# Reservoir recurrence, quantized feed-forward, adaptive RMS norm and multi-head attention

A Trainium2 kernel in raw Bass, and a series of changes to it. Each change is traced through the code, then its result is given.

One block holds a program per engine, ordered only by semaphores; `TS` and `J` are both 4 (a group's gathers add 256 to `q_gathered`), so a group `n` covers four time steps of four stages each, 16 slots in all. `run_groups` unrolls groups 0 to 2, loops to `G - 2` with `Fori`, then unrolls the tail, and inside a group the recurrence runs beside the up projection of the previous group, the down projection of the one before and the attention inputs of the one before that. In the recurrence the tensor engine couples the tanh state through `W_c` into `ic`, the vector engine forms the cubic and the new state, and `pool` prepares the linear parts `lin3a`, `lin4a` and `p_a` through the scratch buffers `pl[0]` to `pl[3]`, counting 15 instructions per step in `pool_rec`. `sp` gathers clipped states into `q_tok` and stores `x1` and `v_tok`; `at` turns a level and a count into a wait value, and `hold` makes its waits and then increments `passed`. After the groups the attention runs over pairs of batch rows and the result is stored.

## The inputs

The reference program's inputs, by name, type and shape:

~~~text
x: float32 [32, 64, 512]
cond_2048: float32 [32, 512]
L0_cond_coupling: float32 [512, 512]
L0_cond_bias: float32 [512]
L0_ffn_w1: float32 [2048, 512]
L0_ffn_w2: float32 [512, 2048]
L1_cond_W_emb: float32 [512, 1024]
L1_cond_b_emb: float32 [1024]
L1_cond_g_norm: float32 [512]
L1_cond_W_qkv: float32 [512, 1536]
L1_cond_g_q: float32 [32]
L1_cond_g_k: float32 [32]
L1_cond_W_out: float32 [512, 512]
L1_ffn_weight: bfloat16 [512, 512]
L1_ffn_bias: bfloat16 [512]
~~~

## The kernel

This version passes the check below. Parts that the changes do not touch are left out, as marked.

~~~python
import concourse.bass as bass
from concourse import mybir
from contextlib import ExitStack
def linear_terms(h, eps, beta, rates):
    def add(*terms):
        out = {}
        for k, d in terms:
            for name, v in d.items():
                out[name] = out.get(name, 0.0) + k * v
        return out
    q = [{"q": 1.0}] + [{f"z{s}": rates[s - 2]} for s in (2, 3, 4)]
    p = [{"p": 1.0}]
    for s in range(3):
        step = rates[s] * eps
        p.append(add((1.0, p[0]), (step, q[s]), (-step * beta, p[s])))
    p_next = add((-1 / 3, p[0]), (1 / 3, p[1]), (2 / 3, p[2]), (1 / 3, p[3]),
                 (rates[3] * eps, q[3]), (-rates[3] * eps * beta, p[3]))
    rest1 = add((-1.0, p[0]))
    rest2 = add((1 / rates[1], q[0]), (-1.0, p[1]))
    rest3 = add((1 / rates[2], q[0]), (-1.0, p[2]))
    rest4 = add((-1 / 3, q[0]), (1 / 3, q[1]), (2 / 3, q[2]), (-rates[3], p[3]))
    return rest1, rest2, rest3, rest4, p_next
def reservoir_ffn_attention_kernel(nc, x, cond, cond_T, coupling_T, bias, w1_T, w2_T, W_emb, b_emb, g_norm,
                                   W_qkv, g_q, g_k, W_out, wf_T, bf, out):
    f32, bf16, f8 = mybir.dt.float32, mybir.dt.bfloat16, mybir.dt.float8e4
    ALU, ACT, AX = mybir.AluOpType, mybir.ActivationFunctionType, mybir.AxisListType.X
    B, T, N = x.shape
    F = w1_T.shape[1]
    P = 128
    J = P // B
    NJ = N // J
    KC = N // P
    FC = F // P
    TS = P // B
    G = T // TS
    STAGES = 4
    SLOTS = TS * STAGES
    D = g_q.shape[0]
    HEADS = N // D
    HR = P // D
    PAIRS = B // 2
    H, EPSILON, ALPHA, BETA, CLAMP = 0.01, 0.08, 0.7, 0.8, 20.0
    SHIFT = ALPHA / BETA
    RATE = [H / 2, H / 2, H, H / 6]
    LIN1, LIN2, LIN3, LIN4, PNEXT = linear_terms(H, EPSILON, BETA, RATE)
    LIFT = [1 + 1 / RATE[0], 1.0, 1.0, 1 + 1 / (3 * RATE[3])]
    IN_SCALE = [1.0, RATE[0], RATE[1], RATE[2]]
    ROUND = 12582912.0
    ROOT_N, ROOT_F = float(N) ** 0.5, float(F) ** 0.5
    x1_dram = nc.dram_tensor("x1_dram", [B, T, N], f32, kind="Internal").ap()
    v_dram = nc.dram_tensor("v_dram", [B, T, N], f32, kind="Internal").ap()
    ctx = ExitStack()
    with ctx:
        def sb(name, shape, dt=f32):
            return ctx.enter_context(nc.sbuf_tensor(name, shape, dt))
        def sem(name):
            return ctx.enter_context(nc.semaphore(name))
        W_c = sb("W_c", [P, KC, N])
        big = sb("big", [P, 16384])
        QT = big[:, 0:8192].rearrange("p (c b t) -> p c b t", c=KC, b=B)
        KT = big[:, 8192:16384].rearrange("p (c b t) -> p c b t", c=KC, b=B)
# ... lines 62 to 118 left out
        PT = at_rest[:, 0:1024].rearrange("p (g t) -> p g t", t=P)
# ... lines 120 to 127 left out
        PS = ctx.enter_context(nc.psum_tensor("PS", [P, 8, 512], f32))
# ... lines 129 to 148 left out
        S = {n: sem(n) for n in names}
        def at(n, level, per, c):
            return n * per + (c - level * per)
        def wait(eng, name, value):
            if isinstance(value, int) and value <= 0:
                return
            eng.wait_ge(S[name], value)
        def hold(eng, *pairs):
            for name, value in pairs:
                wait(eng, name, value)
            eng.sem_inc(S["passed"], 1)
        block = ctx.enter_context(nc.Block())
        def run_groups(eng, group):
            for n in range(3):
                group(n, n)
            with eng.Fori(3, G - 1) as i:
                group(i, 3)
            for n in range(G - 1, G + 3):
                group(n, n)
        def parts(kind):
            return kind < G, kind == G - 1, 1 <= kind <= G, 2 <= kind <= G + 1, 3 <= kind <= G + 2
        def step_of(n, t):
            return n * TS + t
        def slot_of(n, s):
            return n * SLOTS + s
        def load_pair(sp, a, m):
            for w, src in enumerate((QT, KT)):
                sp.dma_start(qk_pair[m][:, w, :, :].rearrange("p c (b t) -> p c b t", b=2),
                             src[:, :, bass.ds(a * 2, 2), :]).then_inc(S[f"pair_loaded{m}"], 16)
            for e in range(2):
                for b in range(2):
                    sp.dma_start(v_pair[m][T * e:T * e + T, b, :, :],
                                 v_dram[bass.ds(a * 2 + b, 1), :, :].rearrange(
                                     "o t (c e f) -> (o t) c e f", e=2, f=P)[:, :, e, :]
                                 ).then_inc(S[f"pair_loaded{m}"], 16)
# ... lines 184 to 186 left out
        def _(sp):
# ... lines 188 to 197 left out
                         w1_T.rearrange("(c p) n -> p c n", p=P)).then_inc(S["ld_w1"], 16)
            sp.dma_start(w2_raw.rearrange("p (c n) -> p c n", c=FC),
                         w2_T.rearrange("(c p) n -> p c n", p=P)).then_inc(S["ld_w2"], 16)
            sp.dma_start(h[:, 0:P].rearrange("p (c b) -> p c b", c=KC),
                         cond_T.rearrange("(c p) b -> p c b", p=P)).then_inc(S["ld_cond"], 16)
            sp.dma_start(qk_sq[:, :, :].rearrange("p a n -> p (a n)"), b_emb.partition_broadcast(P)).then_inc(S["ld_bemb"], 16)
            sp.dma_start(y_q[:, :], g_norm.partition_broadcast(P)).then_inc(S["ld_gnorm"], 16)
            sp.dma_start(W_x[:, :, :], W_qkv.rearrange("(c p) n -> p c n", p=P)).then_inc(S["ld_wqkv"], 16)
            for r in range(HR):
                sp.dma_start(gain_q[D * r:D * r + D, :], g_q.unsqueeze(1)).then_inc(S["ld_gains"], 16)
                sp.dma_start(gain_k[D * r:D * r + D, :], g_k.unsqueeze(1)).then_inc(S["ld_gains"], 16)
            sp.dma_start(wf_raw[:, :, :], wf_T.rearrange("(c p) n -> p c n", p=P)).then_inc(S["ld_wf"], 16)
            sp.dma_start(bf_all[:, :], bf.partition_broadcast(P)).then_inc(S["ld_bf"], 16)
            wait(sp, "w_ready", 1)
            sp.dma_start(w1_raw.rearrange("p (c n) -> p c n", c=KC)[:, :, 0:2 * N],
                         W_emb.rearrange("(c p) n -> p c n", p=P)).then_inc(S["ld_emb"], 16)
            def group(n, kind):
                rec, last, up, down, att = parts(kind)
                if rec and not last:
                    hold(sp, ("drive_ready", n + 1))
                    for j in range(J):
                        sp.dma_start(drive_raw[B * j:B * j + B, :, :],
                                     x[:, bass.ds(n * TS + TS, TS), NJ * j:NJ * j + NJ]).then_inc(S["drive_loaded"], 16)
                if down:
                    hold(sp, ("x1_ready", at(n, 2, 1, 0)))
                    for t in range(TS):
                        sp.dma_start(x_tok[B * t:B * t + B, :],
                                     x[:, bass.ds(n * TS + (t - 2 * TS), 1), :].rearrange("b t d -> (b t) d")
                                     ).then_inc(S["x_loaded"], 16)
                def gather(t):
                    hold(sp, ("q_clipped", step_of(n, t + 1)))
                    for j in range(J):
                        sp.dma_start(q_tok[B * t:B * t + B, NJ * j:NJ * j + NJ],
                                     q_ring[B * j:B * j + B, t, :]).then_inc(S["q_gathered"], 16)
                if att:
                    hold(sp, ("v_ready", at(n, 3, 1, 1)))
                    for t in range(TS):
                        sp.dma_start(v_dram[:, bass.ds(n * TS + (t - 3 * TS), 1), :].rearrange("b t d -> (b t) d"),
                                     v_tok[B * t:B * t + B, :]).then_inc(S["v_stored"], 16)
                if rec:
                    hold(sp, ("q_rounded", at(n, 1, 1, 1)), ("q_absmax", at(n, 1, 1, 1)))
                    gather(0)
                if down:
                    hold(sp, ("x1_ready", at(n, 2, 1, 1)))
                    for t in range(TS):
                        sp.dma_start(x1_dram[:, bass.ds(n * TS + (t - 2 * TS), 1), :].rearrange("b t d -> (b t) d"),
                                     x1[B * t:B * t + B, :]).then_inc(S["x1_stored"], 16)
                if rec:
                    for t in range(1, TS):
                        gather(t)
            run_groups(sp, group)
            wait(sp, "ic_ready", G * SLOTS)
            sp.dma_start(W_o[:, :, :], W_out.rearrange("(c p) n -> p c n", p=P)).then_inc(S["ld_wout"], 16)
            sp.wait_ge(S["qkT_done"], 2 * G)
            sp.wait_ge(S["v_stored"], 16 * TS * G)
            for m in range(2):
                load_pair(sp, m, m)
            with sp.Fori(0, PAIRS // 2 - 1) as i:
                for m in range(2):
                    hold(sp, ("o_ps", i * 2 + (m + 1)))
                    load_pair(sp, i * 2 + (m + 2), m)
            sp.wait_ge(S["x1_stored"], 16 * TS * G)
            def load_x1(a, m):
                sp.dma_start(x1_in[m][:, :], x1_rows[bass.ds(a, 1), :, :].rearrange("a p n -> (a p) n")
                             ).then_inc(S[f"x1_loaded{m}"], 16)
            def store_out(a, m):
                hold(sp, ("f_done", a + 1))
                sp.dma_start(out_rows[bass.ds(a, 1), :, :].rearrange("a p n -> (a p) n"),
                             y_out[m][:, :]).then_inc(S[f"stored{m}"], 16)
            for m in range(2):
                load_x1(m, m)
            with sp.Fori(0, PAIRS // 2 - 1) as i:
                for m in range(2):
                    store_out(i * 2 + m, m)
                    load_x1(i * 2 + (m + 2), m)
            for m in range(2):
                store_out(PAIRS - 2 + m, m)
            for m in range(2):
                sp.wait_ge(S[f"stored{m}"], 16 * (PAIRS // 2))
        @block.gpsimd
        def _(pool):
            nc.gpsimd.memset(ident[:, :], 0.0).then_inc(S["consts_zero"], 1)
            nc.gpsimd.memset(ident_b[:, :], 0.0).then_inc(S["consts_zero"], 1)
            nc.gpsimd.memset(ones[:, :], 1.0).then_inc(S["consts_ready"], 1)
            nc.gpsimd.memset(half[:, :], 0.5).then_inc(S["consts_ready"], 1)
            nc.gpsimd.memset(minus_half[:, :], -0.5).then_inc(S["consts_ready"], 1)
            nc.gpsimd.memset(round_c[:, :], ROUND).then_inc(S["consts_ready"], 1)
            pool.wait_ge(S["consts_zero"], 2)
            for m in (ident, ident_b):
                nc.gpsimd.affine_select(out=m[:, :], in_=m[:, :], compare_op=ALU.not_equal, fill=1.0, base=0,
                                        pattern=[[-1, P]], channel_multiplier=1).then_inc(S["consts_ready"], 1)
            pool.wait_ge(S["ld_bias"], 16 * J)
            nc.gpsimd.tensor_scalar(bias_N[:, :], bias_N[:, :], -SHIFT, None, ALU.add).then_inc(S["bias_shifted"], 1)
            pool.wait_ge(S["bias_shifted"], 1)
            pool.wait_ge(S["consts_ready"], 6)
            def add_bias():
                nc.gpsimd.tensor_tensor(drive[:, :, :], drive_raw[:, :, :],
                                        bias_N[:, :].unsqueeze(1).broadcast_to([P, TS, NJ]),
                                        ALU.add).then_inc(S["drive_ready"], 1)
            pool.wait_ge(S["drive_loaded"], 16 * J)
            add_bias()
            OPS = 15
            def group(n, kind):
                rec, last, up, down, att = parts(kind)
                for s in range(SLOTS):
                    t, stage = divmod(s, STAGES)
                    q = q_ring[:, (t - 1) % TS, :]
                    done = n * (OPS * TS) + t * OPS
                    def op(ins):
                        ins.then_inc(S["pool_rec"], 1)
                    def times(dst, src, k):
                        op(nc.gpsimd.tensor_scalar(dst[:, :], src, float(k), 0.0, ALU.mult, ALU.add))
                    def plus(dst, a, b):
                        return nc.gpsimd.tensor_tensor(dst[:, :], a[:, :], b[:, :], ALU.add)
                    if up and s == 3:
                        wait(pool, "q_sumsq", at(n, 1, 1, 1))
                        wait(pool, "q_scale", at(n, 1, 6, 0))
                        nc.gpsimd.tensor_tensor(norm_q, ss_q, half[:, :], ALU.pow).then_inc(S["q_norm"], 1)
                    if up and s == 13:
                        wait(pool, "h_total", at(n, 1, 2, 1))
                        wait(pool, "h_scale", at(n, 1, 6, 0))
                        nc.gpsimd.tensor_tensor(norm_h, sst_h, half[:, :], ALU.pow).then_inc(S["h_norm"], 1)
                    if down and s == 9:
                        hold(pool, ("x1_sumsq", at(n, 2, 1, 1)))
                        nc.gpsimd.tensor_scalar(var_x, ss_x, 1.0 / N, 1e-6, ALU.mult, ALU.add).then_inc(S["x1_var"], 1)
                        wait(pool, "x1_var", at(n, 2, 1, 1))
                        wait(pool, "x2_scaled", at(n, 2, 1, 0))
                        nc.gpsimd.tensor_tensor(rms_x, var_x, minus_half[:, 0:1], ALU.pow).then_inc(S["x1_rms"], 1)
                    if rec and stage == 0:
                        if kind == 0 and s == 0:
                            pool.wait_ge(S["ld_state"], 32 * J)
                        hold(pool, ("q_clipped", step_of(n, t)), ("p_ready", step_of(n, t + 1)), ("drive_ready", n + 1),
                             ("p_a_ready", step_of(n, t)))
                        times(pl[0], p_st[:, :], LIN3["p"])
                        times(pl[1], q, LIN3["q"])
                        wait(pool, "pool_rec", done + 1)
                        op(nc.gpsimd.tensor_tensor(pl[2][:, :], pl[0][:, :], drive[:, t, :], ALU.add))
                        wait(pool, "pool_rec", done + 3)
                        plus(lin3a, pl[2], pl[1]).then_inc(S["lin3a_ready"], 1)
                    if rec and stage == 1:
                        hold(pool, ("lin3a_ready", step_of(n, t + 1)), ("state_ready", slot_of(n, s)))
                        times(pl[0], drive[:, t, :], RATE[3])
                        times(pl[1], p_st[:, :], LIN4["p"])
                        times(pl[2], q, LIN4["q"])
                        times(pl[3], z[2][:, :], LIN4["z2"])
                        wait(pool, "pool_rec", done + 5)
                        op(plus(pl[0], pl[0], pl[1]))
                        wait(pool, "pool_rec", done + 7)
                        op(plus(pl[2], pl[2], pl[3]))
                        wait(pool, "pool_rec", done + 9)
                        plus(lin4a, pl[0], pl[2]).then_inc(S["lin4a_ready"], 1)
                    if rec and stage == 2:
                        hold(pool, ("lin4a_ready", step_of(n, t + 1)), ("state_ready", slot_of(n, s)))
                        times(pl[0], p_st[:, :], PNEXT["p"])
                        times(pl[1], q, PNEXT["q"])
                        times(pl[2], z[2][:, :], PNEXT["z2"])
                        times(pl[3], z[3][:, :], PNEXT["z3"])
                        wait(pool, "pool_rec", done + 11)
                        op(plus(pl[0], pl[0], pl[1]))
                        wait(pool, "pool_rec", done + 13)
                        op(plus(pl[2], pl[2], pl[3]))
                        wait(pool, "pool_rec", done + 15)
                        plus(p_a, pl[0], pl[2]).then_inc(S["p_a_ready"], 1)
                    if rec and not last and s == SLOTS - 1:
                        wait(pool, "drive_loaded", n * (16 * J) + 32 * J)
                        wait(pool, "v2_ready", step_of(n, TS))
                        add_bias()
                    if att and s in (7, 11):
                        w = 0 if s == 7 else 1
                        hs = slice(HEADS * w, HEADS * w + HEADS)
                        hold(pool, ("qk_sumsq", at(n, 3, 2, w + 1)))
                        nc.gpsimd.tensor_scalar(var_qk[:, hs], ss_qk[:, hs], 1.0 / D, 1e-6, ALU.mult,
                                                ALU.add).then_inc(S["qk_var"], 1)
                        wait(pool, "qk_var", at(n, 3, 2, w + 1))
                        wait(pool, "qk_normed", at(n, 3, 2, 0))
                        nc.gpsimd.tensor_tensor(rms_qk[:, hs], var_qk[:, hs], minus_half[:, :], ALU.pow
                                                ).then_inc(S["qk_rms"], 1)
            run_groups(pool, group)
        @block.scalar
        def _(act):
            act.wait_ge(S["qT_ready"], 1)
            nc.scalar.activation(tanhT[:, :], qT[:, :], ACT.Tanh).then_inc(S["tanh_ready"], 1)
            act.wait_ge(S["ld_w1"], 16)
            nc.scalar.activation(w_view[:, 0:8192], w1_raw, ACT.Abs, accum_out=wsum[:, 0:1]).then_inc(S["wabs"], 1)
            act.wait_ge(S["w_factor"], 2)
            act.wait_ge(S["consts_ready"], 6)
            act.wait_ge(S["wabs"], 2)
            for k, w in enumerate((w1_raw, w2_raw)):
                nc.scalar.activation(w, w, ACT.Identity, scale=wscale[:, k:k + 1], bias=round_c[:, :]
                                     ).then_inc(S["w_scaled"], 1)
            act.wait_ge(S["ada_step"], 3)
            act.wait_ge(S["w_ready"], 2)
            act.wait_ge(S["gains_ready"], 1)
            def group(n, kind):
                rec, last, up, down, att = parts(kind)
                def round_h(level, c):
                    wait(act, "h_scale", at(n, level, 6, 6))
                    hc = h[:, N * c:N * c + N]
                    nc.scalar.activation(hc, hc, ACT.Identity, scale=k_h[4], bias=round_c[:, :]
                                         ).then_inc(S["h_rounded"], 1)
                def gelu(c):
                    wait(act, "up_ready", at(n, 1, 4, c + 1))
                    wait(act, "h_quant", at(n, 1, 2, 0))
                    nc.scalar.activation(h[:, N * c:N * c + N], ps_up[c % 2], ACT.Gelu, scale=k_q[5]
                                         ).then_inc(S["gelu_done"], 1)
                def square_h(c):
                    wait(act, "gelu_done", at(n, 1, 4, c + 1))
                    wait(act, "h_sumsq", at(n, 1, 4, c))
                    wait(act, "h_total", at(n, 1, 2, 0))
                    nc.scalar.activation(junk_h[:, :], h[:, N * c:N * c + N], ACT.Square, accum_out=ss_h[:, c:c + 1]
                                         ).then_inc(S["h_sumsq"], 1)
                for s in range(SLOTS):
# ... lines 410 to 423 left out
                    if att and s == 4:
                        wait(act, "qkv_ready", at(n, 3, 3, 3))
                        wait(act, "v_stored", at(n, 3, 64, 0))
                        nc.scalar.activation(v_tok[:, :], ps_qkv[2], ACT.Copy).then_inc(S["v_ready"], 1)
                    if up and s == 5:
                        wait(act, "q_scale", at(n, 1, 6, 6))
                        wait(act, "q_quant", at(n, 1, 1, 0))
                        nc.scalar.activation(y_q[:, :], q_tok[:, :], ACT.Identity, scale=k_q[4], bias=round_c[:, :]
                                             ).then_inc(S["q_rounded"], 1)
                    if down and s == 8:
                        wait(act, "x1_ready", at(n, 2, 1, 1))
                        wait(act, "x1_sumsq", at(n, 2, 1, 0))
                        wait(act, "x1_var", at(n, 2, 1, 0))
                        nc.scalar.activation(junk_x[:, :], x1[:, :], ACT.Square, accum_out=ss_x
                                             ).then_inc(S["x1_sumsq"], 1)
                    if up and 8 <= s <= 11:
                        gelu(s - 8)
# ... lines 441 to 452 left out
                    if rec and not (last and s == SLOTS - 1):
                        wait(act, "qT_ready", slot_of(n, s + 2))
                        nc.scalar.activation(tanhT[:, :], qT[:, :], ACT.Tanh,
                                             scale=RATE[s % STAGES] if s % STAGES < 3 else 1.0
# ... lines 457 to 478 left out
        def _(dve):
            dve.wait_ge(S["ld_state"], 32 * J)
            nc.vector.transpose(qT[:, :], q_ring[:, TS - 1, :]).then_inc(S["qT_ready"], 1)
            nc.vector.tensor_scalar(p_st[:, :], p_raw[:, :], -SHIFT, None, ALU.add).then_inc(S["p_ready"], 1)
            dve.wait_ge(S["p_ready"], 1)
            dve.wait_ge(S["drive_ready"], 1)
            def drives(t):
                nc.vector.scalar_tensor_tensor(out=v1[:, :], in0=p_st[:, :], scalar=LIN1["p"], in1=drive[:, t, :],
                                               op0=ALU.mult, op1=ALU.add).then_inc(S["v1_ready"], 1)
                nc.vector.scalar_tensor_tensor(out=v2[:, :], in0=p_st[:, :], scalar=LIN2["p"], in1=drive[:, t, :],
                                               op0=ALU.mult, op1=ALU.add).then_inc(S["v2_ready"], 1)
            drives(0)
            dve.wait_ge(S["ld_w2"], 16)
# ... lines 492 to 497 left out
            for k, (w, to) in enumerate(((w1_raw, w_view[:, 0:8192]), (w2_raw, w_view[:, 8192:16384]))):
                dve.wait_ge(S["w_scaled"], k + 1)
                nc.vector.tensor_scalar(w, w, -ROUND, 1.0, ALU.add, ALU.min).then_inc(S["w_clipped"], 1)
                dve.wait_ge(S["w_clipped"], k + 1)
                nc.vector.tensor_scalar(to, w, -1.0, None, ALU.max).then_inc(S["w_ready"], 1)
            dve.wait_ge(S["ld_cond"], 16)
            nc.vector.tensor_copy(cond4.rearrange("p (c t b) -> p c t b", c=KC, t=TS),
# ... lines 505 to 512 left out
            nc.vector.scalar_tensor_tensor(out=ada_scale[:, :], in0=ada_scale[:, :], scalar=1.0, in1=y_q[:, :],
                                           op0=ALU.add, op1=ALU.mult).then_inc(S["ada_step"], 1)
            dve.wait_ge(S["ld_gains"], 32 * HR)
            nc.vector.tensor_scalar(gain_q[:, :], gain_q[:, :], float(D) ** -0.5, None, ALU.mult).then_inc(S["gains_ready"], 1)
            dve.wait_ge(S["ld_wf"], 16)
            nc.vector.tensor_reduce(wf_max, wf_raw[:, :, :].rearrange("p c n -> p (c n)"), AX, ALU.max,
# ... lines 519 to 521 left out
            dve.wait_ge(S["wf_ps"], 2)
            nc.vector.tensor_scalar(wf_max, PS[:, 2, 0:1], 1e-6, None, ALU.max).then_inc(S["wf_step"], 1)
            dve.wait_ge(S["wf_step"], 3)
            nc.vector.reciprocal(wf_scale, wf_max).then_inc(S["wf_step"], 1)
            dve.wait_ge(S["wf_step"], 4)
            nc.vector.tensor_scalar(wf_q[:, :, :], wf_raw[:, :, :], wf_scale, None, ALU.mult, saturate=False).then_inc(S["wf_step"], 1)
            def scales(name, k, mx, norm, root, mean, base):
                nc.vector.tensor_scalar(k[0], norm, 1e-12, 1.0 / root, ALU.max, ALU.mult).then_inc(S[name], 1)
                wait(dve, name, base + 1)
                nc.vector.reciprocal(k[1], k[0]).then_inc(S[name], 1)
                wait(dve, name, base + 2)
                nc.vector.tensor_scalar(k[2], mx, k[1], 1e-5, ALU.mult, ALU.max).then_inc(S[name], 1)
                wait(dve, name, base + 3)
                nc.vector.reciprocal(k[3], k[2]).then_inc(S[name], 1)
                nc.vector.tensor_scalar(k[5], k[2], 1.0 / 127, mean, ALU.mult, ALU.mult).then_inc(S[name], 1)
                wait(dve, name, base + 4)
                nc.vector.tensor_scalar(k[4], k[3], 127.0, k[1], ALU.mult, ALU.mult).then_inc(S[name], 1)
            def group(n, kind):
                rec, last, up, down, att = parts(kind)
                def clip_q(to, count):
                    nc.vector.tensor_scalar(q_ring[:, to, :], q_raw[:, :], CLAMP, -CLAMP, ALU.min, ALU.max
                                            ).then_inc(S["q_clipped"], 1)
                    wait(dve, "q_clipped", count)
                def recurrence(s):
                    t, stage = divmod(s, STAGES)
# ... lines 547 to 553 left out
                    nc.vector.scalar_tensor_tensor(out=sq[:, :], in0=cur, scalar=-k * k / 3, in1=cur,
                                                   op0=ALU.mult, op1=ALU.mult).then_inc(S["square_ready"], 1)
                    if stage == 0:
                        wait(dve, "v2_ready", step + 1)
                        nc.vector.scalar_tensor_tensor(out=lin2[:, :], in0=cur, scalar=LIN2["q"], in1=v2[:, :],
                                                       op0=ALU.mult, op1=ALU.add).then_inc(S["lin2_ready"], 1)
                    elif stage == 1:
                        wait(dve, "lin3a_ready", step + 1)
                        nc.vector.scalar_tensor_tensor(out=lin3[:, :], in0=cur, scalar=LIN3["z2"], in1=lin3a[:, :],
                                                       op0=ALU.mult, op1=ALU.add).then_inc(S["lin3_ready"], 1)
                    elif stage == 2:
                        wait(dve, "lin4a_ready", step + 1)
                        nc.vector.scalar_tensor_tensor(out=lin4[:, :], in0=cur, scalar=LIN4["z3"], in1=lin4a[:, :],
                                                       op0=ALU.mult, op1=ALU.add).then_inc(S["lin4_ready"], 1)
                    elif not (last and t == TS - 1):
                        wait(dve, "p_a_ready", step + 1)
                        nc.vector.scalar_tensor_tensor(out=p_raw[:, :], in0=cur, scalar=PNEXT["z4"], in1=p_a[:, :],
                                                       op0=ALU.mult, op1=ALU.add).then_inc(S["p_rawed"], 1)
                    wait(dve, "square_ready", slot_of(n, s + 1))
                    nc.vector.scalar_tensor_tensor(out=cubic[:, :], in0=sq[:, :], scalar=LIFT[stage], in1=cur,
                                                   op0=ALU.add, op1=ALU.mult).then_inc(S["cubic_ready"], 1)
                    if stage == 3 and not (last and t == TS - 1):
                        wait(dve, "p_rawed", step + 1)
                        nc.vector.tensor_scalar(p_st[:, :], p_raw[:, :], CLAMP - SHIFT, -CLAMP - SHIFT, ALU.min, ALU.max
                                                ).then_inc(S["p_ready"], 1)
                    linear, name = ((v1, "v1_ready"), (lin2, "lin2_ready"), (lin3, "lin3_ready"), (lin4, "lin4_ready"))[stage]
                    wait(dve, name, step + 1)
                    wait(dve, "cubic_ready", slot_of(n, s + 1))
                    nc.vector.scalar_tensor_tensor(out=rest[:, :], in0=cubic[:, :],
                                                   scalar=k * (RATE[3] if stage == 3 else 1.0), in1=linear[:, :],
                                                   op0=ALU.mult, op1=ALU.add).then_inc(S["rest_ready"], 1)
                def new_state(s):
                    t, stage = divmod(s, STAGES)
                    if stage == 3 and not (last and t == TS - 1):
                        if t == TS - 1:
                            wait(dve, "drive_ready", n + 2)
                        wait(dve, "p_ready", step_of(n, t + 2))
                        drives((t + 1) % TS)
                    wait(dve, "rest_ready", slot_of(n, s + 1))
                    wait(dve, "ic_ready", slot_of(n, s + 1))
                    if stage < 3:
                        new = z[stage + 2]
                        nc.vector.tensor_tensor(new[:, :], ic, rest[:, :], ALU.add).then_inc(S["state_ready"], 1)
                    else:
                        new = q_raw
                        nc.vector.scalar_tensor_tensor(out=new[:, :], in0=ic, scalar=RATE[3], in1=rest[:, :],
                                                       op0=ALU.mult, op1=ALU.add).then_inc(S["state_ready"], 1)
                    wait(dve, "state_ready", slot_of(n, s + 1))
                    if not (last and s == SLOTS - 1):
                        nc.vector.transpose(qT[:, :], new[:, :]).then_inc(S["qT_ready"], 1)
                def ternary_input(c):
                    wait(dve, "h_rounded", at(n, 2, 4, 2 * c + 2))
                    wait(dve, "hT_ps", at(n, 2, 2, 0))
                    cs = slice(F // 2 * c, F // 2 * (c + 1))
                    nc.vector.tensor_scalar(r2[:, cs], h[:, cs], -ROUND, None, ALU.add).then_inc(S["h_quant"], 1)
                def keep_hT(c):
                    wait(dve, "hT_ps", at(n, 2, 2, c + 1))
                    wait(dve, "down_ready", at(n, 2, 1, 0))
                    nc.vector.tensor_copy(hT[:, FC // 2 * c:FC // 2 * (c + 1), :],
                                          (ps_T3b, ps_T4b)[c].rearrange("p (c t) -> p c t", c=FC // 2)
                                          ).then_inc(S["hT_ready"], 1)
                def head_sums(w):
                    wait(dve, "qk_squared", at(n, 3, 2, w + 1))
                    wait(dve, "qk_var", at(n, 3, 2, 0))
                    nc.vector.tensor_reduce(ss_qk[:, HEADS * w:HEADS * w + HEADS],
                                            qk_sq[:, w, :].rearrange("p (h d) -> p h d", d=D), AX, ALU.add
                                            ).then_inc(S["qk_sumsq"], 1)
                def head_norm(w):
                    wait(dve, "qk_rms", at(n, 3, 2, w + 1))
                    wait(dve, "qkT_ps", at(n, 3, 2, w))
                    nc.vector.tensor_tensor(qk_n[:, :].rearrange("p (h d) -> p h d", d=D),
                                            ps_qkv[w].rearrange("p (h d) -> p h d", d=D),
                                            rms_qk[:, HEADS * w:HEADS * w + HEADS].unsqueeze(2).broadcast_to([P, HEADS, D]),
                                            ALU.mult).then_inc(S["qk_normed"], 1)
                for s in range(SLOTS):
                    if rec:
# ... lines 630 to 632 left out
                    if up and s == 2:
                        wait(dve, "q_gathered", at(n, 1, 256, 256))
                        nc.vector.tensor_reduce(mx_q, q_tok[:, :], AX, ALU.max, apply_absolute_value=True
                                                ).then_inc(S["q_absmax"], 1)
                    if down and s in (2, 3):
                        keep_hT(s - 2)
                    if att and s in (3, 4):
                        head_sums(s - 3)
                    if up and s == 4:
                        wait(dve, "q_norm", at(n, 1, 1, 1))
                        wait(dve, "q_absmax", at(n, 1, 1, 1))
                        wait(dve, "gelu_done", at(n, 1, 4, 0))
                        scales("q_scale", k_q, mx_q, norm_q, ROOT_N, wmean[:, 0:1], at(n, 1, 6, 0))
                    if up and s == 6:
                        wait(dve, "q_rounded", at(n, 1, 1, 1))
                        wait(dve, "r1T_ps", at(n, 1, 1, 0))
                        nc.vector.tensor_scalar(r1[:, :], y_q[:, :], -ROUND, None, ALU.add).then_inc(S["q_quant"], 1)
                    if up and s == 7:
                        wait(dve, "r1T_ps", at(n, 1, 1, 1))
# ... lines 652 to 654 left out
                    if down and s == 7:
                        wait(dve, "down_ready", at(n, 2, 1, 1))
                        wait(dve, "x_loaded", at(n, 2, 64, 64))
                        wait(dve, "x1_stored", at(n, 2, 64, 0))
                        wait(dve, "x1_sumsq", at(n, 2, 1, 0))
                        nc.vector.scalar_tensor_tensor(out=x1[:, :], in0=ps_down, scalar=k_h[5], in1=x_tok[:, :],
                                                       op0=ALU.mult, op1=ALU.add).then_inc(S["x1_ready"], 1)
                    if att and s == 8:
                        head_norm(0)
# ... lines 664 to 668 left out
                    if down and s == 10:
                        wait(dve, "x1_rms", at(n, 2, 1, 1))
                        wait(dve, "x2T_ps", at(n, 2, 1, 0))
                        nc.vector.scalar_tensor_tensor(out=x2[:, :], in0=x1[:, :], scalar=rms_x, in1=ada_scale[:, :],
                                                       op0=ALU.mult, op1=ALU.mult).then_inc(S["x2_scaled"], 1)
                        wait(dve, "x2_scaled", at(n, 2, 1, 1))
                        nc.vector.tensor_tensor(x2[:, :], x2[:, :], ada_shift[:, :], ALU.add).then_inc(S["x2_ready"], 1)
# ... lines 676 to 698 left out
            def soften(a1, m):
                logits = PS[:, 0:4, 0:256].rearrange("p r (c k) -> p r c k", k=T)
                wait(dve, "logits_ready", a1)
                nc.vector.tensor_reduce(row_max[:, :].rearrange("p (r c) -> p r c", c=KC), logits, AX, ALU.max
                                        ).then_inc(S["max_ready"], 1)
                wait(dve, "max_ready", a1)
                wait(dve, "PT_ps", a1 - 2)
                nc.vector.tensor_tensor(expo[m][:, :, :].rearrange("p (r c) k -> p r c k", c=KC), logits,
                                        row_max[:, :].rearrange("p (r c) -> p r c", c=KC).unsqueeze(3
                                            ).broadcast_to([P, HR, KC, T]), ALU.subtract).then_inc(S["shifted"], 1)
# ... lines 709 to 766 left out
            def mm(o, a, b, start, stop):
                return nc.tensor.matmul(o, a, b, start=start, stop=stop)
# ... lines 769 to 787 left out
                def couple(s):
                    wait(pe, "tanh_ready", slot_of(n, s + 1))
                    for c in range(KC):
                        for j in range(J):
                            m = mm(ic[B * j:B * j + B, :], tanhT[:, B * c:B * c + B], W_c[:, c, NJ * j:NJ * j + NJ],
                                   c == 0, c == KC - 1)
                    m.then_inc(S["ic_ready"], 1)
                def transpose_h(k):
                    wait(pe, "h_quant", at(n, 2, 2, k + 1))
                    if k == 0:
                        wait(pe, "qkT_done", at(n, 4, 2, 2))
                    else:
                        wait(pe, "x2T_ready", at(n, 2, 1, 0))
                    for c in range(FC // 2):
                        f = FC // 2 * k + c
                        m = nc.tensor.transpose((ps_T3b, ps_T4b)[k][:, P * c:P * c + P], r2[:, P * f:P * f + P],
                                                ident_b[:, :])
                    m.then_inc(S["hT_ps"], 1)
                def down_part(k):
                    if k == 0:
                        wait(pe, "w_ready", 2)
                        wait(pe, "gelu_done", at(n, 2, 4, 4))
                        wait(pe, "hT_ready", at(n, 2, 2, 1))
                    if k == 2:
                        wait(pe, "hT_ready", at(n, 2, 2, 2))
                    for c in range(4 * k, 4 * k + 4):
                        m = mm(ps_down, hT[:, c, :], w2_q[:, c, :], c == 0, c == FC - 1)
                    if k == 3:
                        m.then_inc(S["down_ready"], 1)
                def up_part(c):
                    if c == 0:
                        wait(pe, "w_ready", 2)
                        wait(pe, "r1T_ready", at(n, 1, 1, 1))
                    wait(pe, "gelu_done", at(n, 1, 4, c - 1))
                    if c == 1 and down:
                        wait(pe, "x1_ready", at(n, 2, 1, 1))
                    for k in range(KC):
                        m = mm(ps_up[c % 2], r1T[:, k, :], w1_q[:, k, N * c:N * c + N], k == 0, k == KC - 1)
                    m.then_inc(S["up_ready"], 1)
                def project(level, k):
                    w, c = divmod(k, KC)
                    if c == 0:
                        wait(pe, "x2T_ready", at(n, level, 1, 1))
                        if w < 2:
                            wait(pe, "qk_normed", at(n, level, 2, w + 1 - 2))
                        else:
                            wait(pe, "v_ready", at(n, level, 1, 0))
                    m = mm(ps_qkv[w], x2T[:, c, :], W_x[:, c, N * w:N * w + N], c == 0, c == KC - 1)
                    if c == KC - 1:
                        m.then_inc(S["qkv_ready"], 1)
# ... lines 838 to 876 left out
            def logits(a, i, m):
                wait(pe, f"pair_loaded{m}", i * 96 + 96)
                wait(pe, "shifted", a)
                for c in range(KC):
                    for b in range(2):
                        for r in range(HR):
                            mmr = mm(PS[T * b:T * b + T, r, T * c:T * c + T],
                                     qk_pair[m][D * r:D * r + D, 0, c, T * b:T * b + T],
                                     qk_pair[m][D * r:D * r + D, 1, c, T * b:T * b + T], True, True)
                mmr.then_inc(S["logits_ready"], 1)
# ... lines 887 to 945 left out
def kernel(**inputs):
# ... lines 947 to 950 left out
    def laid(name):
        a = _np.asarray(inputs[name])
        return _np.ascontiguousarray(a)
    def turned(name):
        return _np.ascontiguousarray(_np.asarray(inputs[name]).T)
# ... lines 956 to 963 left out
    for name, a in given:
        arrays[f"in_{name}"] = a
        args.append(nc.dram_tensor(f"in_{name}", a.shape, _mybir.dt.from_np(a.dtype), kind="ExternalInput").ap())
    out = nc.dram_tensor("out_y", given[0][1].shape, _mybir.dt.float32, kind="ExternalOutput").ap()
# ... lines 968 to 971 left out
~~~

## The check

Each version is built for the chip and then run in the instruction-level simulator with its race detector on. The run must end, and the outputs must be finite and agree with the reference within bounds. A version can fail by a data race (a PSUM bank conflict among them), a semaphore race, a deadlock, NaN or inf, wrong values, a read of memory that it has not written, or a refusal by the build. The simulator fills memory that was never written with NaN and refuses most reads of bytes that still belong to an earlier tile.

## Change 1, to the kernel above

~~~diff
--- before.py
+++ after.py
@@ -296,7 +296,7 @@
                                         ALU.add).then_inc(S["drive_ready"], 1)
             pool.wait_ge(S["drive_loaded"], 16 * J)
             add_bias()
-            OPS = 15
+            OPS = 18
             def group(n, kind):
                 rec, last, up, down, att = parts(kind)
                 for s in range(SLOTS):
@@ -306,7 +306,7 @@
                     def op(ins):
                         ins.then_inc(S["pool_rec"], 1)
                     def times(dst, src, k):
-                        op(nc.gpsimd.tensor_scalar(dst[:, :], src, float(k), 0.0, ALU.mult, ALU.add))
+                        op(nc.gpsimd.tensor_scalar(dst[:, :], src, float(k), None, ALU.mult))
                     def plus(dst, a, b):
                         return nc.gpsimd.tensor_tensor(dst[:, :], a[:, :], b[:, :], ALU.add)
                     if up and s == 3:
@@ -326,38 +326,43 @@
                     if rec and stage == 0:
                         if kind == 0 and s == 0:
                             pool.wait_ge(S["ld_state"], 32 * J)
-                        hold(pool, ("q_clipped", step_of(n, t)), ("p_ready", step_of(n, t + 1)), ("drive_ready", n + 1),
-                             ("p_a_ready", step_of(n, t)))
+                        hold(pool, ("q_clipped", step_of(n, t)), ("p_ready", step_of(n, t + 1)), ("drive_ready", n + 1))
                         times(pl[0], p_st[:, :], LIN3["p"])
                         times(pl[1], q, LIN3["q"])
                         wait(pool, "pool_rec", done + 1)
                         op(nc.gpsimd.tensor_tensor(pl[2][:, :], pl[0][:, :], drive[:, t, :], ALU.add))
                         wait(pool, "pool_rec", done + 3)
-                        plus(lin3a, pl[2], pl[1]).then_inc(S["lin3a_ready"], 1)
+                        op(plus(lin3a, pl[2], pl[1]))
+                        wait(pool, "pool_rec", done + 4)
+                        pool.sem_inc(S["lin3a_ready"], 1)
                     if rec and stage == 1:
-                        hold(pool, ("lin3a_ready", step_of(n, t + 1)), ("state_ready", slot_of(n, s)))
+                        hold(pool, ("state_ready", slot_of(n, s)))
                         times(pl[0], drive[:, t, :], RATE[3])
                         times(pl[1], p_st[:, :], LIN4["p"])
                         times(pl[2], q, LIN4["q"])
                         times(pl[3], z[2][:, :], LIN4["z2"])
-                        wait(pool, "pool_rec", done + 5)
+                        wait(pool, "pool_rec", done + 6)
                         op(plus(pl[0], pl[0], pl[1]))
-                        wait(pool, "pool_rec", done + 7)
+                        wait(pool, "pool_rec", done + 8)
                         op(plus(pl[2], pl[2], pl[3]))
-                        wait(pool, "pool_rec", done + 9)
-                        plus(lin4a, pl[0], pl[2]).then_inc(S["lin4a_ready"], 1)
+                        wait(pool, "pool_rec", done + 10)
+                        op(plus(lin4a, pl[0], pl[2]))
+                        wait(pool, "pool_rec", done + 11)
+                        pool.sem_inc(S["lin4a_ready"], 1)
                     if rec and stage == 2:
-                        hold(pool, ("lin4a_ready", step_of(n, t + 1)), ("state_ready", slot_of(n, s)))
+                        hold(pool, ("state_ready", slot_of(n, s)))
                         times(pl[0], p_st[:, :], PNEXT["p"])
                         times(pl[1], q, PNEXT["q"])
                         times(pl[2], z[2][:, :], PNEXT["z2"])
                         times(pl[3], z[3][:, :], PNEXT["z3"])
-                        wait(pool, "pool_rec", done + 11)
+                        wait(pool, "pool_rec", done + 13)
                         op(plus(pl[0], pl[0], pl[1]))
-                        wait(pool, "pool_rec", done + 13)
+                        wait(pool, "pool_rec", done + 15)
                         op(plus(pl[2], pl[2], pl[3]))
-                        wait(pool, "pool_rec", done + 15)
-                        plus(p_a, pl[0], pl[2]).then_inc(S["p_a_ready"], 1)
+                        wait(pool, "pool_rec", done + 17)
+                        op(plus(p_a, pl[0], pl[2]))
+                        wait(pool, "pool_rec", done + 18)
+                        pool.sem_inc(S["p_a_ready"], 1)
                     if rec and not last and s == SLOTS - 1:
                         wait(pool, "drive_loaded", n * (16 * J) + 32 * J)
                         wait(pool, "v2_ready", step_of(n, TS))
~~~

The change drops the second operation from `times`, counts the writes of `lin3a`, `lin4a` and `p_a` in `pool_rec`, signals each by `pool.sem_inc` after a wait, and removes three waits from `hold`. Two things are to be checked: whether `OPS` and every `done` offset match the increments of `pool_rec`, and whether each reuse of a `pl` buffer follows its last read.

With `TS = 4`, `done` is `72n + 18t`. In a step, stage 0 raises `pool_rec` by two `times`, the sum into `pl[2]` and `lin3a`: 1 to 4. Stage 1 raises 5 to 8 by `times`, 9 and 10 by sums, 11 by `lin4a`; stage 2 raises 12 to 15, 16, 17 and 18 by `p_a`. That is `OPS`. The waits 1, 3, then 6, 8, 10, then 13, 15, 17 each name the latest input of the instruction behind them. By the Trainium skill's "GPSIMD Engine Reference" a core takes an instruction after its share of the one before, and an instruction completes when all eight cores are done, so counts arrive in issue order.

The last readers of `pl` in a stage are `lin3a`, `lin4a` and `p_a`. `pool` passes 4, 11 or 18, the number issued so far, before the next stage's first `times`, so every reader has completed. The same wait stands before each `pool.sem_inc`, so the vector engine sees the signal after the data. The dropped addition was of 0.0.

Verdict: it passes the check.

Result: the version passed the check.

## Change 2, on top of change 1

~~~diff
--- before.py
+++ after.py
@@ -318,7 +318,7 @@
                         wait(pool, "h_scale", at(n, 1, 6, 0))
                         nc.gpsimd.tensor_tensor(norm_h, sst_h, half[:, :], ALU.pow).then_inc(S["h_norm"], 1)
                     if down and s == 9:
-                        hold(pool, ("x1_sumsq", at(n, 2, 1, 1)))
+                        wait(pool, "x1_sumsq", at(n, 2, 1, 1))
                         nc.gpsimd.tensor_scalar(var_x, ss_x, 1.0 / N, 1e-6, ALU.mult, ALU.add).then_inc(S["x1_var"], 1)
                         wait(pool, "x1_var", at(n, 2, 1, 1))
                         wait(pool, "x2_scaled", at(n, 2, 1, 0))
@@ -326,7 +326,10 @@
                     if rec and stage == 0:
                         if kind == 0 and s == 0:
                             pool.wait_ge(S["ld_state"], 32 * J)
-                        hold(pool, ("q_clipped", step_of(n, t)), ("p_ready", step_of(n, t + 1)), ("drive_ready", n + 1))
+                        wait(pool, "q_clipped", step_of(n, t))
+                        wait(pool, "p_ready", step_of(n, t + 1))
+                        if s == 0:
+                            wait(pool, "drive_ready", n + 1)
                         times(pl[0], p_st[:, :], LIN3["p"])
                         times(pl[1], q, LIN3["q"])
                         wait(pool, "pool_rec", done + 1)
@@ -336,7 +339,7 @@
                         wait(pool, "pool_rec", done + 4)
                         pool.sem_inc(S["lin3a_ready"], 1)
                     if rec and stage == 1:
-                        hold(pool, ("state_ready", slot_of(n, s)))
+                        wait(pool, "state_ready", slot_of(n, s))
                         times(pl[0], drive[:, t, :], RATE[3])
                         times(pl[1], p_st[:, :], LIN4["p"])
                         times(pl[2], q, LIN4["q"])
~~~

Three `hold` calls on `pool`, before `var_x` and in stages 0 and 1, become plain `wait` calls, and `drive_ready` is waited for only at `s == 0`. Two things are to be checked: whether the wait at `s == 0` covers every read of `drive` in the group, and whether each `wait` without the `passed` increment still orders all the reads that follow it.

`drive` is written by `add_bias`: once before the groups and once at `s == SLOTS - 1`, slot 15, of each group but the last. So `drive_ready` reaches `n + 1` when the data of group `n` is in place. `pool` reads `drive[:, t, :]` at stages 0 and 1, slots 0 to 13. All stand behind the wait at `s == 0` in `pool`'s program and before slot 15 of the same group, and `pool` passes `done + 18` at slot 14 before it rewrites `drive`. One wait covers all eight reads.

`hold` made the same `wait` calls before its increment, so the values are unchanged. `x1_sumsq` at `n - 1` comes from the `Square` activation that writes `ss_x`, which `var_x` reads. `p_ready` at `4n + t + 1` counts the first `p_st` plus one per finished step, and `q_clipped` at `4n + t` counts one clip per step. `state_ready` at `16n + 4t + 1` counts the `z[2]` of this step. Stage 1 reads `p_st` and `q` behind stage 0's waits. These values come from data instructions, and the increment stood after the waits.

Verdict: it passes the check.

Result: the version passed the check.

## Change 3, to the kernel above

~~~diff
--- before.py
+++ after.py
@@ -326,8 +326,7 @@
                     if rec and stage == 0:
                         if kind == 0 and s == 0:
                             pool.wait_ge(S["ld_state"], 32 * J)
-                        hold(pool, ("q_clipped", step_of(n, t)), ("p_ready", step_of(n, t + 1)), ("drive_ready", n + 1),
-                             ("p_a_ready", step_of(n, t)))
+                        hold(pool, ("q_clipped", step_of(n, t)), ("p_ready", step_of(n, t + 1)), ("drive_ready", n + 1))
                         times(pl[0], p_st[:, :], LIN3["p"])
                         times(pl[1], q, LIN3["q"])
                         wait(pool, "pool_rec", done + 1)
~~~

The wait on `p_a_ready` is removed from the stage 0 `hold` on `pool`, which keeps `q_clipped`, `p_ready` and `drive_ready`. Two things are to be checked: whether the awaited value of `p_ready` implies, through `p_rawed`, that the previous step's `p_a` is written, and whether stage 0 overwrites `pl[0]` and `pl[2]` only after `plus(p_a, pl[0], pl[2])` has read them.

Number the steps `S = 4n + t`. `pool` waits for `p_ready` at `S + 1`. The vector engine raises it once before the groups and once in stage 3 of each step but the very last, so `S + 1` means that step `S - 1` has rewritten `p_st`. That write stands behind `wait(dve, "p_rawed", step + 1)`, and the instruction that raises `p_rawed` stands behind `wait(dve, "p_a_ready", step + 1)`; for step `S - 1` both values are `S`. So `p_a_ready` has reached `S`, the very value the dropped wait named.

`plus(p_a, pl[0], pl[2])` carries the increment of `p_a_ready` itself, and the Trainium skill's "PSUM — Partial Sum Buffer" states that engine-attached updates fire on completion. Its reads of `pl[0]` and `pl[2]` are therefore over before stage 0 writes them. `pl[1]` and `pl[3]` were last read by the two sums before it, which `wait(pool, "pool_rec", done + 15)` had already seen complete. At `S = 0` the awaited `p_ready` is 1, from the first `p_st`, and no earlier `p_a` exists.

Verdict: it passes the check.

Result: the version passed the check.

## Change 4, on top of change 1

~~~diff
--- before.py
+++ after.py
@@ -296,7 +296,7 @@
                                         ALU.add).then_inc(S["drive_ready"], 1)
             pool.wait_ge(S["drive_loaded"], 16 * J)
             add_bias()
-            OPS = 18
+            OPS = 15
             def group(n, kind):
                 rec, last, up, down, att = parts(kind)
                 for s in range(SLOTS):
~~~

The constant `OPS`, from which `done` is computed as the base of every `pool_rec` wait, goes from 18 to 15. Two things are to be checked: whether `done` equals the number of `pool_rec` increments made before each step, and whether each wait on `pool_rec` passes only after the `pl`, `lin3a`, `lin4a` or `p_a` write that it stands for has completed.

In the version it starts from, a step raises `pool_rec` 18 times: four in stage 0, seven in stage 1 and seven in stage 2. `done` is now `60n + 15t`. At step 0 it is 0 and agrees. That step ends with a wait for `done + 18`, so step 1 of group 0 begins with the count at 18 and `done` at 15.

In its stage 0, `times(pl[0], p_st[:, :], LIN3["p"])` makes increment 19. The sum into `pl[2]`, which reads `pl[0]`, waits for `done + 1`, that is 16, and the count of 18 already meets it. The `hold` in front covers `q`, `p_st` and `drive`, all older data. No semaphore orders the read of `pl[0]` after its write: a data race.

A second fault lies behind it. `done + 4` is 19, met by that first `times`, so `pool.sem_inc(S["lin3a_ready"], 1)` can run before `lin3a`, increment 22, is written. The read of `pl[0]` comes earlier in `pool`'s program and is met first.

Verdict: it fails with a data race.

Result: the version failed with a data race.

~~~text
RaceCondition: Single-core race (core 0)
READ(pl0) without proper synchronization with prior op WRITE(pl0) which is Pool instruction #34, but this READ is only synchronized with Pool instructions through #33.
Prior Instruction I-649 :  PL TensorScalarPtr out=[dt.float32@pl0_set:[[128, 128], [1, 128]]] in=[dt.float32@p_st_set:[[128, 128], [1, 128]], -0.9996801024] op0=AluOpType.mult reverse0=False op1=AluOpType.bypass reverse1=False apply_transpose=False is_tensor_scalar_addr=False is_scalar_tensor_tensor=False is_tensor_tensor_scan=False negate_second_output=False  update:S[pool_rec]++1
Current Instruction I-652 :  PL TensorTensor wait:S[pool_rec]>=16 out=[dt.float32@pl2_set:[[128, 128], [1, 128]]] in=[dt.float32@pl0_set:[[128, 128], [1, 128]], dt.float32@drive_set+128:[[512, 128], [1, 128]]] op=AluOpType.add  update:S[pool_rec]++1
~~~
